# A change to a kernel

A Trainium2 kernel in raw Bass. Each change is traced through the code before it is run; then its result is given, and at the end why.

## The inputs

The reference program's inputs, by name, type and shape:

~~~text
L0_attn_hidden_states: float32 [4, 256, 512]
L0_attn_w_qkv: float32 [768, 512]
L0_attn_b_qkv: float32 [768]
L0_attn_w_dense: float32 [512, 512]
L0_attn_b_dense: float32 [512]
L0_ffn_k0: bool [512, 512]
L0_ffn_s0: float32 []
L0_ffn_k1: bool [512, 512]
L0_ffn_s1: float32 []
L0_ffn_k2: bool [512, 512]
L0_ffn_s2: float32 []
L1_attn_Wq: float32 [4096, 512]
L1_attn_Wk: float32 [1024, 512]
L1_attn_Wv: float32 [1024, 512]
L1_attn_Wo: float32 [512, 4096]
L1_attn_Wg: float32 [4096, 512]
L1_attn_Win: float32 [32, 512]
L1_attn_dt_bias: float32 [32]
L1_attn_A_log_bias: float32 [32]
L1_attn_gnorm_w: float32 [128]
L1_ffn_qweight: int32 [8, 512, 16]
L1_ffn_lut4: float32 [512, 16]
L1_ffn_lut8: float32 [512, 256]
L1_ffn_bias: float32 [512]
L2_attn_attn_qkvw: float32 [512, 1536]
L2_attn_attn_qkvb: float32 [1536]
L2_attn_attn_ow: float32 [512, 512]
L2_attn_attn_ob: float32 [512]
L2_ffn_weight: float32 [512, 512]
L2_ffn_bias: float32 [512]
L2_ffn_lora_A: float32 [3, 16, 512]
L2_ffn_lora_B: float32 [3, 512, 16]
L2_ffn_lora_start_indices: int32 [4]
L3_attn_wq: float32 [512, 512]
L3_attn_wk: float32 [512, 512]
L3_attn_wv: float32 [512, 512]
L3_attn_wo: float32 [512, 512]
L3_ffn_qweight: float32 [512, 512]
L3_ffn_scale: float32 [512, 1]
~~~

## The kernel

This version passes the check below. Parts that the changes do not touch are left out, as marked.

~~~python
from contextlib import ExitStack
import concourse.bass as bass
from concourse import mybir
F32 = mybir.dt.float32
F32R = mybir.dt.float32r
BF16 = mybir.dt.bfloat16
I32 = mybir.dt.int32
U8 = mybir.dt.uint8
ALU = mybir.AluOpType
ACT = mybir.ActivationFunctionType
AX = mybir.AxisListType
ENG = mybir.EngineType
P = 128
BATCH, SEQ, DIM = 4, 256, 512
KT = DIM // P
TT = SEQ // P
# ... lines 17 to 26 left out
LAYERS = ["l0f", "l0a", "l0f", "l1f", "l1a", "l1f", "l2f", "l2a", "l2f", "l3f", "l3a", "l3e"]
FFN = {"l0f", "l1f", "l2f", "l3f", "l3e"}
STEPS = {k: 4 for k in LAYERS}
STEPS["l1a"] = GROUPS * BATCH
SOFTMAX = {
    "l0a": dict(kv=8, causal=True, rope=0, scale=1.0 / 16.0),
    "l2a": dict(kv=32, causal=False, rope=None, scale=0.25),
    "l3a": dict(kv=32, causal=True, rope=1, scale=0.25),
}
for c in SOFTMAX.values():
# ... lines 37 to 45 left out
def _incs():
# ... lines 47 to 49 left out
    for n in ("xn", "lnT", "xh", "xT"):
        t[n] = {"init": 2, "l1a": (6, 0, 2), **{k: (0, 2, 0) for k in every}, "l3e": (0, 2, -2)}
    for n, k in (("mv", 1), ("rn", 1), ("rr", 1), ("xc", 2)):
        t[n] = {"l1a": (3 * k, 0, 0), **{f: (0, k, 0) for f in FFN}, "l3e": (0, k, -k)}
    for n in ("out", "res"):
        t[n] = {k: (0, 2, 0) for k in every + ["l1a"]}
# ... lines 56 to 61 left out
    t["nm"] = {s: (0, 4, 0) for s in soft if SOFTMAX[s]["causal"]}
    t["qe"] = {s: (0, 4 if SOFTMAX[s]["full"] else 3, 0) for s in soft if SOFTMAX[s]["rope"] is not None}
    t["qkv"] = {s: (0, len(SOFTMAX[s]["parts"]), 0) for s in soft}
    t["ve"] = {s: (0, SOFTMAX[s]["vuse"], 0) for s in soft}
    t["tf"] = {s: (0, 4 * SOFTMAX[s]["turns"], 0) for s in soft}
    t["te"] = {s: (0, 2 * SOFTMAX[s]["turns"], 0) for s in soft}
    t["td"] = {s: (0, 2 * SOFTMAX[s]["turns"], 0) for s in soft}
    for n, k in (("pq", 2), ("pk", 1), ("pg", 1), ("rq", 2), ("rk", 2), ("dex", 2), ("dsel", 1), ("ps", 3), ("mm", 3),
                 ("py", 2), ("ge", 2), ("gl", 1), ("ge1", 1), ("gt", 2), ("sq", 2), ("sqh", 2), ("ql", 2), ("pss", 2), ("lnb", 2), ("rs", 2), ("zz", 2), ("ff", 2),
                 ("fh", 2), ("fl", 2)):
        t[n] = {"l1a": (0, k, 0)}
    t["gb"] = {"l1a": (32, 32, 0)}
# ... lines 74 to 77 left out
def following(l, s):
    if l == len(LAYERS) - 1 and s >= 2:
# ... lines 80 to 82 left out
    return (l + 1, 0) if LAYERS[l + 1] in FFN or LAYERS[l + 1] == "l1a" else None
GATED_SLOT = (0, 2, 3, 1)
def has_norm(l, s):
    return l < len(LAYERS) - 1 or s < BATCH - 1
# ... lines 87 to 119 left out
for c in SOFTMAX.values():
# ... lines 121 to 130 left out
def layers(steps, pre):
    for l, kind in enumerate(LAYERS):
        pre(l)
        if kind == "l1a":
            steps["l1a"](l)
            continue
        if kind in SOFTMAX:
# ... lines 138 to 140 left out
class Ledger:
    def __init__(self, incs):
        self.incs, self.tally = incs, {}
    def start(self, name, layer):
        total = self.incs[name].get("init", 0)
        for k in LAYERS[:layer]:
# ... lines 147 to 149 left out
    def at(self, name, layer, step, k):
        a, b, _ = self.incs[name].get(LAYERS[layer], (0, 0, 0))
# ... lines 152 to 154 left out
    def behind(self, name, layer, k):
        a, b, _ = self.incs[name].get(LAYERS[layer], (0, 0, 0))
        return self.start(name, layer) + a + b * STEPS[LAYERS[layer]] + k
    def check(self):
        for name, by in self.incs.items():
            for l in [None, *range(len(LAYERS))]:
                if l is None:
                    want = by.get("init", 0)
                else:
                    a, b, c = by.get(LAYERS[l], (0, 0, 0))
                    want = a + b * STEPS[LAYERS[l]] + c
                got = self.tally.get((name, "init" if l is None else l), 0)
                assert want == got, (name, l, "table", want, "program", got)
def build(nc, dram, out, chains):
    ctx = ExitStack()
    with ctx:
# ... lines 171 to 174 left out
        S = {n: sem("s_" + n) for n in [*INCS, *(
            "x_first x_in ident consts facs pads cload u8load l1load wload0 wload1 wprep0 wprep1 wdq wdqT wdqE idx dtr winS tri sp1 spa gin gmm gready gtT gstore osto "
            "poolc dvec actc pec").split()]}
        led = Ledger(INCS)
        class Eng:
# ... lines 180 to 189 left out
            def norm(self, layer, n):
                self.to(layer, n, "norm" if LAYERS[layer] == "l1a" else "step")
            def value(self, name, k):
                if self.l is None:
                    return k
                if self.part == "norm":
                    return led.before(name, self.l, self.s * (led.incs[name]["l1a"][0] // 3) + k)
# ... lines 197 to 209 left out
            def sig(self, ins, name, n=1):
                ins.then_inc(S[name], n)
                kind = "init" if self.l is None else self.l
                led.tally[(name, kind)] = led.tally.get((name, kind), 0) + n
                return ins
# ... lines 215 to 249 left out
        fa = sb("fa", 10448)[:, :]
        ident = sb("ident", P)[:, :]
        ones = fa[:, 9216:9216 + P]
        identb = sb("identb", P, BF16)[:, :]
        masks = [sb(f"mask{i}", P, BF16)[:, :] for i in range(4)]
        ropes = sb("ropes", 2 * TT * 2 * HD)[:, :].rearrange("p (r t c d) -> p r t c d", r=2, t=TT, c=2)
        small = sb("small", 320)[:, :]
        mrow = sb("mrow", SEQ, F32R)[:, :]
        o = [0]
        def take(n):
            o[0] += n
            assert o[0] <= 10448, o
            return fa[:, o[0] - n:o[0]]
        class Views:
            def __init__(self, c, rings, ks_at, vv_at, ce_at, ln_at):
                cut = lambda at, n: fa[:, at:at + n]
                self.qT, self.kT = (r.rearrange("p (o h t) -> p o h t", o=4, t=SEQ) for r in rings)
                self.qs = cut(0, 2048).rearrange("p (t h c) -> p t h c", t=TT, h=HALF)
                self.ks = cut(ks_at, TT * c["kslots"] * STK).rearrange("p (t h c) -> p t h c", t=TT, c=STK)
                self.pt = cut(4096, 2048).rearrange("p (r n) -> p r n", r=4)
                n = TT * c["kv"] * VW
                self.vflat = [cut(vv_at + s * (n + VWIN - VW), n + VWIN - VW) for s in range(2)]
                self.vv = [v[:, 0:n].rearrange("p (t h c) -> p t h c", t=TT, c=VW) for v in self.vflat]
                self.ce, self.ln = cut(ce_at, 512), cut(ln_at, DIM)
# ... lines 274 to 279 stand in the diff
        ltmp = take(1024)
        lgb = take(1024)
        ldd = take(1024)
        ldx = take(512)
        lM = take(1536)
        lsg = take(1024)
        lrs = take(1024)
        lk = take(256)
        lv = take(256)
        lsq, ones_r = lM[:, 0:1024], mrow[:, 0:P]
        lrope = take(512).rearrange("p (c t) -> p c t", c=2)
        o2 = [0]
        def col(n, view=small):
            o2[0] += n
            assert o2[0] <= 320
            return view[:, o2[0] - n:o2[0]]
        stats = col(12).rearrange("p (t n) -> p t n", t=TT)
        mv = col(4).rearrange("p (t n) -> p t n", t=TT)
        nw = col(12).rearrange("p (a t) -> p a t", t=TT)
        fmv = col(8).rearrange("p (u t n) -> p u t n", u=2, t=TT)
        fnw = col(20).rearrange("p (u a t) -> p u a t", u=2, t=TT)
        facs = col(6)
# ... lines 302 to 317 left out
        PS = ctx.enter_context(nc.psum_tensor("PS", [P, 8, 512], F32))
# ... lines 319 to 332 left out
        wqkv = {k: pair(wC, 0, KT, c["wide"]) for k, c in SOFTMAX.items()}
        wo = {k: pair(wC, 2 * KT * c["wide"], KT, DIM) for k, c in SOFTMAX.items()}
# ... lines 335 to 340 left out
        spare = xn.rearrange("p t n -> p (t n)")
# ... lines 342 to 351 left out
        lraw = fa[:, 0:SEQ]
        lin = (rt[:, 0:SEQ], rt[:, SEQ:2 * SEQ])
        w1rows = [w1f[s][:, :, :].rearrange("p k (o n) -> p k o n", n=P) for s in range(2)]
        kbytes = fa[:, 2048:2048 + 3 * 512].bitcast(U8).rearrange("p (m k n) -> p m k n", m=3, k=KT)
        views = {
            "l0a": Views(SOFTMAX["l0a"], (rt, kT_l0a), 2048, 6144, 3584, 3072),
            "l2a": Views(SOFTMAX["l2a"], (rt, wB), 2048, 6144, 8864, 8352),
            "l3a": Views(SOFTMAX["l3a"], (rt, wA[:, 0:4096]), 2048, 6144, 8864, 8352),
        }
        by_tiles = lambda ap: ap.rearrange("p (t h d) -> p t h d", t=TT, d=HD)
        views["l0a"].qf, views["l0a"].kf = by_tiles(fa[:, 8768:9280]), by_tiles(dq[:, 5888:6144])
# ... lines 363 to 405 left out
                else:
                    E.need("qe", k + 1)
                    if part == "kv":
                        E.need("ve", 1)
            elif what == "c":
                E.need("td" if k % 2 else "te", k // 2 + 1)
            else:
                if what == "w":
                    E.wait(S["wdqE"], 2 * k + 2)
                    return
                name = {"m": "me", "x": "cn", "n": "xT", "o": "ol", "r": "res"}[what]
                E.need(name, k + 1)
        def dve_pre(E, dve):
            def softmax_pre(l):
                V = views[LAYERS[l]]
                for s in range(2):
                    dve.memset(V.vv[s][:, :, :, HD:VW], 1.0)
                    dve.memset(V.vflat[s][:, V.vflat[s].shape[1] - (VWIN - VW):], 0.0)
                E.link(dve.memset(fa[:, 0:2048], 0.0))
                E.link(dve.memset(V.ks.rearrange("p t h c -> p (t h c)"), 0.0))
                dve.memset(V.ks[:, :, :, 48:49], 1.0).then_inc(S["pads"], 1)
            def pre(l):
# ... lines 428 to 434 stand in the diff
                        E.link(dve.tensor_reduce(lcnt[:, 8 + b:9 + b], lcnt[:, 4:8], AX.X, ALU.add))
                    E.link(dve.tensor_scalar(lmask, lcnt[:, 8:12], rnum, None, ALU.is_equal))
                if l == 3:
                    dve.wait_ge(S["l1load"], 48)
                    E.link(dve.tensor_copy(winh, winr))
                    dve.tensor_tensor(winl, winr, f32(winh), ALU.subtract).then_inc(S["winS"], 1)
                if l == 7:
                    E.need_layer("gb", 4)
                    E.need_layer("res", 6)
                    softmax_pre(l)
                if l == 10:
                    E.need_layer("res", 9)
                    softmax_pre(l)
            return pre
        def pe_pre(E, pe):
            def pre(l):
                if l == 1:
                    pe.wait_ge(S["consts"], 2)
                if l == 3:
                    pe.wait_ge(S["wdqE"], 8)
                if l in WREADY:
                    chunks_ready(pe, done[WREADY[l]])
# ... lines 457 to 461 left out
        def scaled_chunks(name, pr):
            src = dram[name]
            h, l = (v.rearrange("p k n -> p (k n)") for v in pr)
            return [(src[:, 2 * c:2 * c + 512], "scaled", h[:, c:c + 256], l[:, c:c + 256]) for c in range(0, h.shape[1], 256)]
        def bias_chunks(name, view):
            n = dram[name].shape[0]
            return [(dram[name][c:c + 512].partition_broadcast(P), "bias", view[:, c:c + 512], None) for c in range(0, n, 512)]
# ... lines 469 to 524 left out
        def _(sp):
            E = Eng(sp, None)
            def maxima_rows(l, b, ks=range(4)):
                V = views[LAYERS[l]]
# ... lines 529 to 533 left out
            for b in range(BATCH):
                sp.dma_start(x[:, 2 * b:2 * b + 2, :], dram["x"][b].rearrange("(t p) d -> p t d", p=P)).then_inc(S["x_in" if b else "x_first"], 16)
                if b == 0:
                    sp.dma_start(fa[:, 2048:2048 + 3 * 512].bitcast(I32), dram["k_l0f"]).then_inc(S["u8load"], 16)
# ... lines 538 to 567 left out
        def _(pool):
# ... lines 569 to 578 left out
            E.link(pool.memset(ident, 0.0))
            pool.affine_select(out=ident, in_=ident, compare_op=ALU.not_equal, fill=1.0, base=0,
                               pattern=[[-1, P]], channel_multiplier=1).then_inc(S["ident"], 1)
# ... lines 582 to 590 left out
            def prepare(ch, slot, landed, n):
# ... lines 592 to 597 left out
                if kind == "bias":
# ... lines 599 to 615 left out
            def newton(l, n):
                u = n % 2
                v, y, a, r, mu = (fnw[:, u, i, :] for i in range(5))
                E.norm(l, n)
                E.need("mv", 1)
                E.need("xn", -2)
                E.sig(pool.tensor_scalar(mu, fmv[:, u, :, 0], -1.0, None, ALU.mult), "rn")
                for i in range(3):
                    E.link(pool.tensor_tensor(a, y, y, ALU.mult))
                    E.link(pool.tensor_tensor(a, a, v, ALU.mult))
                    E.link(pool.tensor_scalar(a, a, -0.5, 1.5, ALU.mult, ALU.add))
                    if i < 2:
                        E.link(pool.tensor_tensor(y, y, a, ALU.mult))
                E.sig(pool.tensor_tensor(r, y, a, ALU.mult), "rr")
# ... lines 630 to 634 left out
                        at = masks[i][32 * r:32 * (r + 1), :]
                        ins = pool.affine_select(out=at, in_=at, compare_op=ALU.is_ge, fill=MASKED, base=-by * 32 * ((r - i) % 4),
                                                 pattern=[[by, P]], channel_multiplier=-by)
                        if (i, r) != (3, 3):
                            E.link(ins)
                ins.then_inc(S["consts"], 1)
            for n in range(4):
                newton(0, n)
                if n == 3:
                    causal_masks()
                straight("l0a", (0, 5, 10, 11)[n], (5, 10, 11, 13)[n])
            straight("b1f")
            for ot in range(4):
                pool.wait_ge(S["idx"], ot + 1)
                acc = dqacc[ot % 2]
                if ot >= 2:
                    pool.wait_ge(S["wdqT"], ot - 1)
                E.link(pool.tensor_scalar(acc, idx[:, ot, :], 0.0, lut[:, ot, 0:1], ALU.is_equal, ALU.mult))
                for c in range(1, 16):
                    E.link(pool.tensor_scalar(dqtmp, idx[:, ot, :], float(c), lut[:, ot, c:c + 1], ALU.is_equal, ALU.mult))
                    ins = pool.tensor_tensor(acc, acc, dqtmp, ALU.add)
                    if c < 15:
# ... lines 657 to 667 stand in the diff
                E.link(pool.memset(tri, 1.0))
                ins = pool.affine_select(out=tri, in_=tri, compare_op=ALU.is_ge, fill=0.0, base=base, pattern=[[by, P]],
                                         channel_multiplier=-by)
                if tri is upto:
                    E.link(ins)
            ins.then_inc(S["tri"], 1)
            newton(3, 1)
            E.need_layer("res", 2)
            straight("k0")
            newton(3, 2)
            newton(3, 3)
            for n in range(3):
                newton(4, n)
            straight("b2f")
            L = 4
            E.link(pool.memset(ones, 1.0))
            E.link(pool.tensor_copy(ones_r, ones))
            def lows(step):
                E.to(L, step)
                for c in range(TT):
                    E.need("sqh", c + 1)
                    at = slice(c * 512, (c + 1) * 512)
# ... lines 690 to 729 left out
                        weights(g, step - (3 if g else 2), "pq", 2, 3)
                    if g == GROUPS - 1 and b > 1:
                        straight("b2a", 2 * b - 3, 2 * b - 2)
                    if step:
                        rests(step - 1)
                    if b == 1 and g % 2:
                        weights(g - 1, step - 2, "out", 2, 13)
                    if b == BATCH - 1:
                        weights(g, step, "pg", 1, 5)
                    if g == GROUPS - 1 and 0 < b < BATCH - 1:
                        straight("b2a", 2 * b - 2, 2 * b - 1)
            for g in range(GROUPS):
                group(g)
            lows(GROUPS * BATCH - 1)
            newton(5, 0)
            rests(GROUPS * BATCH - 1)
            E.need_layer("res", 4)
            for n in range(1, 8):
                newton(5 + n // 4, n % 4)
                straight("l2f", LOADS_L2F[n - 1], LOADS_L2F[n])
                straight("l2a", LOADS_L2A[n - 1], LOADS_L2A[n])
# ... lines 751 to 759 stand in the diff
                straight("l3a", n, n + 1)
            for n in range(3):
                newton(11, n)
        @block.scalar
        def _(act):
            E = Eng(act, "actc")
            E.begin()
            def ln_hi(slot, bank=6):
                for t in range(TT):
                    E.need("lnT", t + 1)
                    E.sig(act.activation(xT(slot, 0)[:, :, t * P:(t + 1) * P],
                                         PS[:, bank + t, :].rearrange("p (k n) -> p k n", k=KT), ACT.Copy), "xh")
            def centre(l, n):
                u, nb = n % 2, (n + 1) % BATCH
                E.norm(l, n)
# ... lines 775 to 790 stand in the diff
                    centre(*following(l, b))
            def l0f(l):
                def hidden(b, m):
                    full, raw_, hi = (("h1", "h1r", "h1h"), ("h2", "h2r", "h2h"))[m]
                    E.to(l, b)
                    for j in range(2):
                        E.need(full, j + 1)
                        raw = hraw[:, m, j * 512:(j + 1) * 512]
                        E.need(("h1l", "h2l")[m], j - 1)
                        bank = 2 * pair_of(l, m) + j
                        E.sig(act.activation(raw, PS[:, bank, :], ACT.Relu, scale=scl[:, m:m + 1]), raw_)
                        E.sig(act.activation(hid[:, m, 0, 2 * j:2 * j + 2, :].rearrange("p k t -> p (k t)"), PS[:, bank, :], ACT.Relu,
# ... lines 803 to 809 stand in the diff
                    ln_hi((b + 1) % 2)
                    next_norm(l, b)
                    hidden(b, 1)
            def ffn(l):
                first_norm(l)
                for b in range(BATCH):
                    if LAYERS[l] == "l2f":
                        E.to(l, b)
                        E.need("lt", 1)
                        E.need("tm", 0)
                        E.sig(act.activation(lraw, PS[:, 4 + b % 2, 0:SEQ], ACT.Copy, scale=lmask[:, b:b + 1]), "lr")
# ... lines 821 to 827 stand in the diff
            def softmax(l):
                c, V = SOFTMAX[LAYERS[l]], views[LAYERS[l]]
                cols = 384 if c["causal"] else 512
                act.wait_ge(S["pads"], 1 + [1, 7, 10].index(l))
                def exps(slot):
                    b, i = divmod(slot, 16)
                    E.to(l, b)
                    for j in range(2):
                        E.need("s2f", 2 * i + j + 1)
                        if j == 0:
                            E.need("pv", 4 * (i // 2))
                        E.sig(act.activation(V.pt[:, 2 * (i % 2) + j, 0:cols], PS[:, j, 0:cols], ACT.Exp, scale=c["scale"]), "pt")
                def evict_values(slot):
                    b, i = divmod(slot, 16)
                    E.to(l, b)
                    E.need("pv", 2 * i + 2)
                    E.need("ct", i // 4)
                    E.sig(act.activation(V.ce, PS[:, 6, :], ACT.Copy), "ce")
                def heads_of(b, hh, k, bank):
                    E.to(l, b)
                    E.need("tf", 2 * c["turns"] * hh)
                    src = source(V, c, hh, k, bank)
                    copies = range(2) if k and not c["full"] else [None]
                    for at, name in ((0, "sh"), (16 if k else 32, "sd")):
                        for a_ in copies:
                            ins = act.activation(stacks(V, c, k, at, a_).bitcast(F32R), src, ACT.Copy)
                        E.sig(ins, name)
                def project(b, k, bank):
                    part = c["parts"][k]
                    E.to(l, b)
                    if part[0] == "v":
                        t = int(part[1])
                        E.need("qkv", k + 1)
                        E.sig(act.activation(V.vv[b % 2][:, t, :, 0:HD], PS[:, bank, :].rearrange("p (h d) -> p h d", d=HD), ACT.Copy), "ve")
                        return
                    E.need(*(("qkv", k + 1) if c["rope"] is None else ("qe", k + 1)))
                    if part == "kv":
                        E.sig(act.activation(V.vv[b % 2][:, :, :, 0:HD], PS[:, bank, :].rearrange("p (t a h d) -> p t a h d", t=TT, a=2, d=HD)[:, :, 1],
                                             ACT.Copy), "ve")
# ... lines 867 to 869 left out
                def work(what, b, k):
                    bank = work_bank(c, what, b, k)
                    E.to(l, b)
                    if what == "p":
                        project(b, k, bank)
                    elif what == "c" and k % 2 == 0:
                        dst, view = turned_to(V, c, k)
                        E.need("tf", k + 1)
                        E.sig(act.activation(dst, view(PS[:, bank, :]), ACT.Copy), "te")
                    elif what == "m":
                        E.need("mt", k + 1)
                        E.need("mr", 32 * k)
                        E.sig(act.activation(mrow[0:8, :], PS[0:8, bank, 0:SEQ], ACT.Copy), "me")
                    elif what == "w":
                        act.wait_ge(S["wdqT"], k + 1)
                        act.activation(w1rows[0][:, :, k, :], PS[:, bank, :].rearrange("p (k n) -> p k n", k=KT), ACT.Copy).then_inc(S["wdqE"], 1)
                    elif what in ("n", "o"):
                        slot = (b + 1) % 2 if what == "n" else out_slot(b)
                        if what == "n" and not c["full"] and b >= 2:
                            E.to(l, b - 2)
                            E.need("out", 2)
                            E.to(l, b)
                        E.need(*(("lnT", k + 1) if what == "n" else ("ot", k + 1)))
                        E.sig(act.activation(xT(slot, 0)[:, :, k * P:(k + 1) * P], PS[:, bank, :].rearrange("p (k n) -> p k n", k=KT),
                                             ACT.Copy), "xh" if what == "n" else "oh")
# ... lines 895 to 900 stand in the diff
                        evict_values(slot - 7)
                    for what, b, k in extras(c, slot - 1):
                        if turns_first(what, k):
                            work(what, b, k)
                    for what, b, k in extras(c, slot):
                        if not turns_first(what, k):
                            work(what, b, k)
                    if not c["full"] and slot % 16 == 2 and 0 <= slot < 64:
                        heads_of(slot // 16, 1, 1, None)
            def l1a(l):
                E.to(l, 0, "pre")
                for j in range(3):
                    scaled(l, j)
                    ln_hi(GATED_SLOT[j + 1])
                    if j < 2:
                        centre(l, j + 1)
                act.wait_ge(S["sp1"], 1)
                E.link(act.activation(s3, s2, ACT.Exp, scale=-1.0))
                act.activation(s4, s3, ACT.Ln, bias=1.0).then_inc(S["spa"], 1)
                act.wait_ge(S["l1load"], 48)
                act.activation(aneg, dtb[:, 1, :], ACT.Exp).then_inc(S["spa"], 1)
                act.wait_ge(S["gready"], 1)
# ... lines 923 to 931 left out
                def norm(step):
                    E.to(l, step)
                    for c in range(TT):
                        E.need("fl", 0)
                        E.need("pss", c + 1)
                        E.sig(act.activation(lrs[:, c * 512:(c + 1) * 512], PS[:, 3 + c, :], ACT.Ln, scale=1.0 / LD, bias=epscol), "lnb")
                    for c in range(TT):
                        E.need("lnb", c + 1)
                        E.sig(act.activation(lrs[:, c * 512:(c + 1) * 512], lrs[:, c * 512:(c + 1) * 512], ACT.Exp, scale=-0.5), "rs")
                def his(step):
                    E.to(l, step)
                    for c in range(TT):
                        E.need("ff", c + 1)
                        E.sig(act.activation(fcol(0, c), lrs[:, c * 512:(c + 1) * 512], ACT.Copy), "fh")
                def group(g, first_group):
                    def decay(b):
                        E.to(l, g * BATCH + b)
                        E.need("dsel", 1)
                        for t in range(TT):
                            for h in range(GH):
                                at = (t * GH + h) * P
                                ins = act.activation(ldd[:, at:at + P], ldd[:, at:at + P], ACT.Exp, bias=gs_[:, 2 * b + t, h:h + 1])
# ... lines 954 to 963 left out
                    def gate(b):
# ... lines 965 to 967 left out
                        for j in range(2):
                            E.sig(act.activation(gview(j), PS[:, 3 + j, :].rearrange("p (h c i) -> p h c i", h=2, c=TT),
                                                 ACT.Exp, scale=-1.0), "ge")
                        E.need("ge", 2)
                        E.sig(act.activation(lsg, lsg, ACT.Ln, bias=1.0), "gl")
                        E.need("gl", 1)
                        E.sig(act.activation(lsg, lsg, ACT.Exp, scale=-1.0), "ge1")
# ... lines 975 to 978 left out
                        for c in range(TT):
                            E.need("sq", c + 1)
                            E.sig(act.activation(sqh[:, c * 512:(c + 1) * 512], lsq[:, c * 512:(c + 1) * 512], ACT.Copy), "sqh")
# ... lines 982 to 996 left out
            act.wait_ge(S["ident"], 1)
            act.activation(identb, ident, ACT.Copy)
# ... lines 999 to 1002 left out
            layers(dict(l0f=l0f, ffn=ffn, softmax=softmax, l1a=l1a), pre=lambda l: None)
        @block.vector
        def _(dve):
            E = Eng(dve, "dvec")
            E.begin()
            def ln_moments(nb):
                for t in range(TT):
                    ins = dve.bn_stats(stats[:, t, :], x[:, xt(nb, t), :])
# ... lines 1011 to 1014 left out
            def ln_rows(nb):
# ... lines 1016 to 1023 left out
                for t in range(TT):
                    E.sig(dve.tensor_scalar(xn[:, t, :], x[:, xt(nb, t), :],
                                            mv[:, t, 0:1], y[:, t:t + 1], ALU.subtract, ALU.mult), "xn")
# ... lines 1027 to 1034 left out
                    E.need("out", t + 1)
                    xs = x[:, xt(b, t), :]
                    if factor is None:
                        ins = dve.tensor_tensor(xs, PS[:, banks[t], :], xs, ALU.add)
                    else:
                        ins = dve.scalar_tensor_tensor(xs, PS[:, banks[t], :], factor, xs, ALU.mult, ALU.add)
                    E.sig(ins, "res")
            def moments(l, n):
                u, nb = n % 2, (n + 1) % BATCH
                made = (l if n < BATCH - 1 else l + 1) - 1
                if made >= 0:
                    E.to(made, STEPS[LAYERS[made]] - BATCH + nb)
                    E.need("res", 2)
                E.norm(l, n)
                E.need("rr", -1)
                for t in range(TT):
                    ins = dve.bn_stats(stats[:, t, :], x[:, 2 * nb + t, :])
                E.link(ins)
                for t in range(TT):
                    ins = dve.bn_aggr(fmv[:, u, t, :], stats[:, t, :])
                E.link(ins)
                v, y = fnw[:, u, 0, :], fnw[:, u, 1, :]
# ... lines 1057 to 1063 stand in the diff
                    moments(*following(l, b))
            def gather(l, nb):
                if nb:
                    E.to(l - 1, nb)
                    E.need("res", 2)
                else:
                    E.to(l, 1)
                    E.need("res", 0)
                for t in range(TT):
                    ins = dve.bn_stats(stats[:, t, :], x[:, 2 * nb + t, :])
                E.link(ins)
                for t in range(TT):
                    ins = dve.bn_aggr(amv[:, max(nb - 1, 0), t, :], stats[:, t, :])
                E.link(ins)
            def l0f(l):
                def hidden(b, m):
                    raw_, hi, lo = (("h1r", "h1h", "h1l"), ("h2r", "h2h", "h2l"))[m]
                    E.to(l, b)
                    for j in range(2):
                        E.need(raw_, j + 1)
                        E.need(hi, j + 1)
                        E.sig(dve.tensor_tensor(hid[:, m, 1, 2 * j:2 * j + 2, :].rearrange("p k t -> p (k t)"),
# ... lines 1086 to 1103 left out
                if LAYERS[l + 1] in SOFTMAX:
# ... lines 1105 to 1108 left out
            def ffn(l):
                first_norm(l)
                for b in range(BATCH):
                    if LAYERS[l] == "l2f":
# ... lines 1113 to 1117 left out
                    if (l, b) == (3, BATCH - 1):
                        moments(l + 1, 1)
                    E.to(l, b)
                    if has_norm(l, b):
                        ln_lo((b + 1) % 2)
                    if b == BATCH - 1 and l < len(LAYERS) - 1 and LAYERS[l + 1] in SOFTMAX:
# ... lines 1124 to 1158 left out
            def softmax(l):
                c, V = SOFTMAX[LAYERS[l]], views[LAYERS[l]]
# ... lines 1161 to 1184 left out
                def norm(b, t):
# ... lines 1186 to 1190 left out
                    E.sig(dve.tensor_scalar(V.ln, x[:, 2 * ((b + 1) % BATCH) + t, :], amv[:, i, t, 0:1], anw[:, 1, i, t:t + 1],
                                            ALU.subtract, ALU.mult), "xn")
# ... lines 1193 to 1239 left out
                def work(what, b, k):
# ... lines 1241 to 1249 left out
                        dve.wait_ge(S["wdqE"], 2 * k + 1)
                        dve.tensor_tensor(w1rows[1][:, :, k, :], PS[:, bank, :].rearrange("p (k n) -> p k n", k=KT),
                                          f32(w1rows[0][:, :, k, :]), ALU.subtract).then_inc(S["wdqE"], 1)
                    elif what in ("n", "o"):
                        slot = (b + 1) % 2 if what == "n" else out_slot(b)
                        E.need("xh" if what == "n" else "oh", k + 1)
                        E.sig(dve.tensor_tensor(xT(slot, 1)[:, :, k * P:(k + 1) * P], PS[:, bank, :].rearrange("p (k n) -> p k n", k=KT),
                                                f32(xT(slot, 0)[:, :, k * P:(k + 1) * P]), ALU.subtract), "xT" if what == "n" else "ol")
                    elif what == "x":
                        E.need("ct", k + 1)
                        E.need("ot", 0)
                        E.need("cn", k)
                        pc = PS[:, bank, :].rearrange("p (t h c) -> p t h c", t=TT, c=VWIN)
                        r4 = rcp.rearrange("p t (h a) -> p t h a", a=1)
                        E.link(dve.reciprocal(r4, pc[:, :, :, HD:VW]))
                        E.sig(dve.tensor_tensor(xn[:, :, k * P:(k + 1) * P].rearrange("p t (h d) -> p t h d", d=HD), pc[:, :, :, 0:HD],
                                                r4.broadcast_to([P, TT, 8, HD]), ALU.mult), "cn")
                    elif what == "r":
                        E.need("out", k + 1)
                        E.sig(dve.tensor_tensor(x[:, 2 * b + k, :], PS[:, bank, :], x[:, 2 * b + k, :], ALU.add), "res")
                gathers = {-5: 3, 45: 0}
# ... lines 1271 to 1276 stand in the diff
                    for what, nb, k in extras(c, slot - 1):
                        if what == "p" and sums_late(k):
                            rotated_sum(nb, k)
                    if c["rope"] is not None and i in late and 0 <= b + late[i][0] < BATCH:
                        rests(b + late[i][0], late[i][1])
                    for w in extras(c, slot):
                        work(*w)
                    if slot in gathers:
                        gather(l, gathers[slot])
                    if -4 <= slot < 0 or 46 <= slot < 50:
                        roots(3 if slot < 0 else 1, (slot + 4) % 50)
                    if i in norms and 0 <= b < BATCH:
                        norm(b, norms.index(i))
            def l1a(l):
                moments(l, 2)
                for j in range(3):
                    E.norm(l, j)
                    ln_lo(GATED_SLOT[j + 1])
                dve.wait_ge(S["dtr"], 1)
                v3 = lambda ap: ap.rearrange("p (t h) -> p t h", h=HEADS)
                b3 = lambda ap: ap.broadcast_to([P, 8, HEADS])
# ... lines 1298 to 1319 left out
                def scaled(step):
                    E.to(l, step)
                    E.need("gt", 2)
                    for c in range(TT):
                        E.need("sq", c + 1)
                        z = lsg[:, c * 512:(c + 1) * 512]
                        E.sig(dve.scalar_tensor_tensor(z, PS[:, 6 + c, :], gcol, z, ALU.mult, ALU.mult), "zz")
# ... lines 1327 to 1336 left out
                def group(g, i):
# ... lines 1338 to 1389 left out
                    for b in range(BATCH):
# ... lines 1391 to 1411 left out
                        scaled(step)
# ... lines 1413 to 1423 left out
                moments(l + 1, 0)
# ... lines 1425 to 1437 left out
            layers(dict(l0f=l0f, ffn=ffn, softmax=softmax, l1a=l1a), pre=dve_pre(E, dve))
        @block.tensor
        def _(pe):
            E = Eng(pe, "pec")
            E.begin()
            def ln_T(bank=6):
                for t in range(TT):
                    E.need("xn", t + 1)
                    for k in range(KT):
                        ins = pe.transpose(PS[:, bank + t, k * P:(k + 1) * P], xn[:, t, k * P:(k + 1) * P], ident)
                    E.sig(ins, "lnT")
            def product(dst, terms, begun=False):
                for i, (a, b_) in enumerate(terms):
                    ins = pe.matmul(dst, a, b_, start=(i == 0 and not begun), stop=(i == len(terms) - 1), skip_group_check=True)
                return ins
            def rows(slot, t, w, c0, n, bias=None, ks=KT):
                r = [(xT(slot, a)[:, k, t * P:(t + 1) * P], w[b_][:, k, c0:c0 + n])
                     for k in range(ks) for a, b_ in ((0, 0), (1, 0), (0, 1))]
                return r + ([(ones65[0:65, :], bias[0:65, :])] if bias is not None else [])
            def norm_T(l, n):
                E.norm(l, n)
                for t in range(TT):
# ... lines 1460 to 1466 stand in the diff
                    if l == 0 and b == 0:
                        pe.wait_ge(S["wdq"], m + 1)
                    E.to(l, b)
                    for ft in range(KT):
                        src = (lambda k, s: xT(b % 2, s)[:, k, :]) if m == 0 else (lambda k, s: hid[:, 0, s, k, :])
                        ins = product(PS[:, 2 * pair_of(l, m) + ft // 2, (ft % 2) * SEQ:(ft % 2 + 1) * SEQ],
                                      [(w0f[m][:, k, ft * P:(ft + 1) * P], src(k, s)) for k in range(KT) for s in range(2)])
                        if ft % 2:
                            E.sig(ins, ("h1", "h2")[m])
                def output(b):
                    E.to(l, b)
                    if l == 0 and b == 0:
                        pe.wait_ge(S["wdq"], 3)
                    E.need("h2l", 2)
                    E.need("res", 0)
                    for t in range(TT):
                        E.sig(product(PS[:, 4 + t, :], [(hid[:, 1, s, k, t * P:(t + 1) * P], w0f[2][:, k, :])
                                                        for k in range(KT) for s in range(2)]), "out")
                for b in range(BATCH):
                    E.to(l, b)
                    E.need("xT", 0)
                    if b == 0:
# ... lines 1489 to 1499 left out
            def begin_next(l, n):
# ... lines 1501 to 1504 left out
                if LAYERS[l + 1] == "l0f":
# ... lines 1506 to 1513 left out
                for i in range(4 * n, min(4 * n + 4, 2 * BEGUN)):
                    t, j = divmod(i, BEGUN)
                    a, b_ = rows(0, t, weights_of[LAYERS[l + 1]], 0, DIM)[j]
                    pe.matmul(PS[:, 2 + t, :], a, b_, start=(j == 0), stop=False, skip_group_check=True)
            def ffn(l):
                kind = LAYERS[l]
                w = weights_of[kind]
                bias = {"l1f": bias_l1f, "l2f": bias_l2f, "l3f": None, "l3e": None}[kind]
                for b in range(BATCH):
                    u = b % 2
                    E.to(l, b)
                    if b or LAYERS[l - 1] != "l1a":
                        E.need("res", 0 if b == 0 and LAYERS[l - 1] not in FFN else -2)
# ... lines 1527 to 1530 left out
                    for t in range(TT):
                        E.to(l, b)
                        E.need("xT", t - 1)
                        begun = b == 0 and LAYERS[l - 1] not in FFN
                        terms = rows(u, t, w, 0, DIM, bias)[BEGUN if begun else 0:]
# ... lines 1536 to 1542 left out
                        if t == 0 and kind != "l2f" and has_norm(l, b):
                            if b == 0 and LAYERS[l - 1] == "l1a":
                                E.need("res", 0)
                            norm_T(l, b)
            def softmax(l):
                c, V, w = SOFTMAX[LAYERS[l]], views[LAYERS[l]], wqkv[LAYERS[l]]
                bias = None if LAYERS[l] == "l3a" else bias_attn
# ... lines 1550 to 1557 left out
                def project(b, k):
# ... lines 1559 to 1561 left out
                    if part[0] == "v":
                        t = int(part[1])
                        ins = product(PS[:, bank, :], rows(b % 2, t, w, 1024, DIM, None if bias is None else bias[:, 1024:1024 + DIM]))
                    else:
                        c0 = {"q": 0, "k": DIM}[part[0]] + (0 if part == "kv" else int(part[1]) * 256)
                        for t in range(TT):
                            ins = product(PS[:, bank, t * 256:(t + 1) * 256],
                                          rows(b % 2, t, w, c0, 256, None if bias is None else bias[:, c0:c0 + 256]))
                    E.sig(ins, "qkv")
                def stacked(b, k):
# ... lines 1572 to 1576 left out
                    for n in range(4):
# ... lines 1578 to 1583 left out
                        ins = pe.transpose(PS[:, bank, n * P:(n + 1) * P], stack[:, t, 2 * pair:2 * pair + 2, :].rearrange("p h c -> p (h c)"),
                                           ident)
                    E.sig(ins, "tf")
                def turned(what, b, k):
                    bank = take(what, b, k)
                    if what == "w":
                        pe.wait_ge(S["wdq"], 3 + k + 1)
                        for n in range(KT):
                            ins = pe.transpose(PS[:, bank, n * P:(n + 1) * P], dqacc[k % 2][:, n * P:(n + 1) * P], ident)
                        ins.then_inc(S["wdqT"], 1)
                    elif what == "m":
# ... lines 1595 to 1597 left out
                        for t in range(TT):
                            ins = pe.transpose(PS[0:8, bank, t * P:(t + 1) * P], nm[:, k % 2, t, :], ident)
                        E.sig(ins, "mt")
                    elif what == "x":
                        E.need("ce", k + 1)
                        for t in range(TT):
                            for a_ in range(2):
                                ins = pe.transpose(PS[:, bank, (2 * t + a_) * P:(2 * t + a_ + 1) * P],
                                                   V.ce[:, a_ * SEQ + t * P:a_ * SEQ + (t + 1) * P], ident)
                        E.sig(ins, "ct")
                    elif what == "n":
                        E.need("xn", k + 1)
                        for n in range(KT):
                            ins = pe.transpose(PS[:, bank, n * P:(n + 1) * P], V.ln[:, n * P:(n + 1) * P], ident)
                        E.sig(ins, "lnT")
                    else:
                        E.need("cn", 4)
                        for n in range(KT):
                            ins = pe.transpose(PS[:, bank, n * P:(n + 1) * P], xn[:, k, n * P:(n + 1) * P], ident)
                        E.sig(ins, "ot")
                def outputs(b, t):
                    bank = take("r", b, t)
                    E.need("ol", 2)
                    bo = None if bias is None else bias[:, c["wide"]:c["wide"] + DIM]
                    E.sig(product(PS[:, bank, :], rows(out_slot(b), t, wo[LAYERS[l]], 0, DIM, bo)), "out")
# ... lines 1623 to 1712 left out
            def l1a(l):
# ... lines 1714 to 1723 left out
                def decay_sums():
# ... lines 1725 to 1731 left out
                    for c in range(2):
                        ins = pe.transpose(PS[:, 6, 256 + c * P:256 + (c + 1) * P], gT[:, c, :], ident)
# ... lines 1734 to 1833 left out
                for t in range(TT):
                    E.need("xT", 2)
                    for j, (a, b_) in enumerate(rows(0, t, weights_of[LAYERS[l + 1]], 0, DIM)[:BEGUN]):
# ... lines 1837 to 1841 left out
            layers(dict(l0f=l0f, ffn=ffn, softmax=softmax, l1a=l1a), pre=pe_pre(E, pe))
# ... lines 1843 to 1858 left out
    I = {k: np.asarray(v) for k, v in inputs.items()}
# ... lines 1860 to 1917 left out
~~~

## The check

Each version is built for the chip and then run in the instruction-level simulator with its race detector on. The run must end, and the outputs must be finite and agree with the reference within bounds. A version can fail by a data race, a semaphore race, a deadlock, NaN or inf, wrong values, a read of memory that it has not written, or a refusal by the build. The simulator fills memory that was never written with NaN and refuses most reads of bytes that still belong to an earlier tile.

## Change 1, to the kernel above

~~~diff
--- before.py
+++ after.py
@@ -274,6 +274,10 @@
                 self.qf = self.kf = self.tmp = None
         xn = fa[:, 9424:10448].rearrange("p (t n) -> p t n", t=TT)
         xnb = (xn, fa[:, 7168:8192].rearrange("p (t n) -> p t n", t=TT))
+        def normed(l, n):
+            if n == 0 and l and LAYERS[l - 1] in SOFTMAX:
+                return fa[:, 2048:3072].rearrange("p (t n) -> p t n", t=TT)
+            return xnb[n % 2]
         hraw = fa[:, 0:2 * 1024].rearrange("p (a n) -> p a n", a=2)
         o[0] = 0
         lq = take(1024)
@@ -428,7 +432,7 @@
                 if l == 1:
                     E.need_layer("res", 0)
                     softmax_pre(l)
-                if l == 2:
+                if l == 3:
                     E.link(dve.tensor_copy(lcnt[:, 0:4], lst.bitcast(I32)))
                     for b in range(BATCH):
                         E.link(dve.tensor_scalar(lcnt[:, 4:8], lcnt[:, 0:4], float(b), None, ALU.is_le))
@@ -657,11 +661,13 @@
                         E.link(ins)
                 ins.then_inc(S["wdq"], 1)
                 pool.wait_ge(S["wdq"], 3 + ot + 1)
+            newton(2, 0)
             E.need_layer("res", 1)
             for dst, src in ((winr, dram["win"]), (dtb, dram["dtb"]), (lrope, dram["lrope"])):
                 pool.dma_start(dst, src).then_inc(S["l1load"], 16)
             for n in range(4):
-                newton(2, n)
+                if n:
+                    newton(2, n)
                 straight("g0", 4 * n, 4 * n + 4 if n < 3 else None)
             newton(3, 0)
             for tri, by, base in ((upto, 1, 0), (behind, -1, -1)):
@@ -751,9 +757,11 @@
             E.to(7, BATCH - 1)
             E.need("qkv", 6)
             straight("l3q")
+            newton(8, 0)
             E.need_layer("res", 7)
             for n in range(4):
-                newton(8, n)
+                if n:
+                    newton(8, n)
                 straight("l3f", 2 * n, 2 * n + 2)
             for n in range(4):
                 newton(9, n)
@@ -775,16 +783,16 @@
                 E.need("rn", 1)
                 E.need("lnT", -2)
                 for t in range(TT):
-                    E.sig(act.activation(xnb[u][:, t, :], x[:, 2 * nb + t, :], ACT.Identity, bias=fnw[:, u, 4, t:t + 1]), "xc")
+                    E.sig(act.activation(normed(l, n)[:, t, :], x[:, 2 * nb + t, :], ACT.Identity, bias=fnw[:, u, 4, t:t + 1]), "xc")
             def scaled(l, n):
                 u = n % 2
                 E.norm(l, n)
                 E.need("rr", 1)
                 for t in range(TT):
                     E.need("xc", t + 1)
-                    E.sig(act.activation(xnb[u][:, t, :], xnb[u][:, t, :], ACT.Copy, scale=fnw[:, u, 3, t:t + 1]), "xn")
+                    E.sig(act.activation(normed(l, n)[:, t, :], normed(l, n)[:, t, :], ACT.Copy, scale=fnw[:, u, 3, t:t + 1]), "xn")
             def first_norm(l):
-                if l == 0 or LAYERS[l - 1] not in FFN:
+                if l == 0 or LAYERS[l - 1] == "l1a":
                     centre(l, 0)
             def next_norm(l, b):
                 if following(l, b):
@@ -803,7 +811,7 @@
                                              scale=scl[:, m:m + 1]), hi)
                 first_norm(l)
                 for b in range(BATCH):
-                    if has_norm(l, b):
+                    if has_norm(l, b) and (b or not l):
                         scaled(l, b)
                     hidden(b, 0)
                     E.to(l, b)
@@ -821,7 +829,8 @@
                         E.sig(act.activation(lin[0], PS[:, 4 + b % 2, 0:SEQ], ACT.Copy, scale=lmask[:, b:b + 1]), "lh")
                     if not has_norm(l, b):
                         continue
-                    scaled(l, b)
+                    if b or LAYERS[l - 1] not in SOFTMAX:
+                        scaled(l, b)
                     E.to(l, b)
                     ln_hi((b + 1) % 2)
                     next_norm(l, b)
@@ -895,6 +904,9 @@
                 def turns_first(what, k):
                     return what == "p" and c["rope"] is not None and c["parts"][k][0] != "v"
                 for slot in range(FIRST_SLOT, LAST_SLOT):
+                    if slot == 72:
+                        centre(l + 1, 0)
+                        scaled(l + 1, 0)
                     if LAG <= slot < LAG + 64:
                         exps(slot - LAG)
                     if slot % 4 == 2 and 10 <= slot <= 70:
@@ -1057,7 +1069,7 @@
                 E.link(dve.tensor_scalar(v, fmv[:, u, :, 1], EPS, None, ALU.add))
                 E.sig(dve.tensor_scalar(y.bitcast(I32), v.bitcast(I32), -0.5, MAGIC, ALU.mult, ALU.add), "mv")
             def first_norm(l):
-                if l == 0 or LAYERS[l - 1] in SOFTMAX:
+                if l == 0:
                     moments(l, 0)
             def next_norm(l, b):
                 if following(l, b):
@@ -1271,6 +1283,8 @@
                 late = {12: (1, 0), 13: (1, 1), 4: (0, 2), 5: (0, 3)} if c["full"] else {12: (1, 0), 13: (1, 1), 4: (0, 3), 5: (0, 2)}
                 norms = (3, 4) if c["full"] else (4, 6)
                 for slot in range(FIRST_SLOT, LAST_SLOT):
+                    if slot == 68:
+                        moments(l + 1, 0)
                     b, i = divmod(slot, 16)
                     if 0 <= slot < 64:
                         maxima(slot)
@@ -1460,7 +1474,7 @@
                     E.need("xn", t + 1)
                     E.need("xT", t - 1)
                     for k in range(KT):
-                        ins = pe.transpose(PS[:, 6 + t, k * P:(k + 1) * P], xnb[n % 2][:, t, k * P:(k + 1) * P], ident)
+                        ins = pe.transpose(PS[:, 6 + t, k * P:(k + 1) * P], normed(l, n)[:, t, k * P:(k + 1) * P], ident)
                     E.sig(ins, "lnT")
             def l0f(l):
                 def hidden(b, m):
~~~

### Trace

1. Hunks in order.
 - `normed(l, n)`: for n == 0 after a softmax layer it returns fa[2048:3072], otherwise `xnb[n % 2]`.
 - DVE `pre`: the lcnt/lmask chain moves from l == 2 to l == 3.
 - Pool: newton(2,0) moves ahead of `need_layer("res",1)`, with n = 1..3 left in the loop.
 - Pool: newton(8,0) likewise moves ahead of `need_layer("res",7)`.
 - ACT: `centre` and `scaled` use `normed`, and `first_norm` runs only for l == 0 or after l1a.
 - ACT: l0f skips scaled(2,0), and ffn skips scaled(l,0) after softmax.
 - ACT softmax: slot 72 runs centre(l+1,0) and scaled(l+1,0).
 - DVE: `first_norm` runs only for l == 0, and softmax slot 68 runs moments(l+1,0).
 - PE: `norm_T` reads `normed`.
 Semaphores touched: mv, rn, rr, xc, xn.

2. Which layers? LAYERS is 0 l0f, 1 l0a, 2 l0f, 3 l1f, 4 l1a, 5 l1f, 6 l2f, 7 l2a, 8 l2f, 9 l3f, 10 l3a, 11 l3e. Softmax layers are 1, 7, 10, so the moved norms are (2,0), (8,0), (11,0).
 - DVE: `moments` leaves the heads of 2, 8, 11 and returns at slot 68 of 1, 7, 10, one each.
 - ACT centre: the old test `not in FFN` covered 2, 8, 11 and 5. Layer 5 stays through `== "l1a"`.
 - ACT scaled: in l0f, `(b or not l)` keeps (0,0) and drops (2,0). In ffn, (8,0) and (11,0) drop and (5,0) stays.
 Each is made exactly once.

3. Does the ledger count match? `sig` tallies under `self.l`. `moments`, `centre` and `scaled` all call `E.norm(l, n)` with the new layer, so increments are tallied under 2, 8 or 11 as before. `Ledger.check` sees the same totals.

4. Does the changed `E.l` leak into later softmax work? On ACT after slot 72, `exps`, `evict_values`, `heads_of` and `work` each begin with `E.to(l, b)`. On DVE after slot 68, `maxima` is limited to slot < 64, `gathers` holds -5 and 45, and `roots` ends at 49. What remains is `work`, whose opening lines are left out. It serves different b values per call and uses relative `E.need`, so it must position itself even in the passing version.

5. Is fa[2048:3072] free at slot 72? `V.ks = cut(ks_at, ...)` with ks_at = 2048 holds the key stacks. For l0a, `ln` starts at 3072 and `ce` at 3584. `qs` is 0:2048 and `pt` starts at 4096. So the overlap is with ks. The last printed ACT write is `heads_of(3,1,1)` at slot 50. The PE "tf" transposes read them.
 Just before, at slot 70 (70 % 4 == 2), ACT runs evict_values(63): b = 3, i = 15, `E.need("pv", 32)`. That is the last value product of batch 3. It needs scores from all the turned keys, so it follows every tf transpose of the layer. The Trainium skill's TensorE page says MATMULs start and complete in program order, so this wait covers those reads. Any DVE low parts in ks were written before those transposes read them. The write is ordered.

6. Who overwrites the region before PE reads it? In layer 2, `hraw` is fa[0:2048] and ends at the boundary. xnb[1] is 7168:8192. In layer 8, `lraw` is fa[0:256]. The next ks memset is `softmax_pre(10)` behind `need_layer("res", 9)`, long after the layer 8 transposes. l1a's `ldd` (3072:4096) and `lgb` (2048:3072) belong to layer 4. The Pool DMA for lrope goes to 8704:9216 (1024*4+512+1536+1024+1024+256+256 = 8704). The places of winr and dtb are left out, and they are loaded in layer 2 after res of layer 1. This stays open, with nothing printed against it.

7. Old xn buffer: n = 2 is now its first user in layer 2. `centre(2,2)` needs lnT -2, so norm_T of (2,0) is done, and on PE that follows the "ot" transposes that read xn. DVE's cn writes precede those. Ordered. The n = 1 buffer is unchanged. With the new place, (2,0) may overlap the "cn"/"ot" tail of batch 3 without touching xn.

8. Inputs of the early moments: for (2,0), nb = 1, made = 1, `E.to(1, 4-4+1)`, need res 2: the residual of batch 1, finished well before slot 68. x[:, 2:4] is not rewritten until layer 2 step 1. `stats` is shared with gather, whose last use is slot 45, closed by `E.link`. `fmv[:,0]` and fnw rows 0 and 1 were last read by newton(0,2). `E.need("rr",-1)` at norm(2,0) is 4-1 = 3, exactly after it. For layer 8 the same holds with newton(6,2), and for layer 11 with newton(9,2).

9. newton(2,0) writes mu and r in fnw[:,0], last read by centre/scaled(0,2). `E.need("xn",-2)` at the start of layer 2 lies later than those. Its input comes through mv. Fine.

10. Semaphore race on xn? Layer 1's last xn increments are DVE `norm(3, t)`, at slots up to 48+6 = 54. ACT's xn for (2,0) follows rn, which follows mv, which DVE signals at slot 68, after those increments. So no wait on layer 1's xn can be met by the new ones. mv stays on DVE, rn/rr on Pool, xc on ACT.

11. Deadlock: ACT at slot 72 waits rn, then rr, from Pool. Pool must be at newton(2,0). Before it is the dequant loop, where ot = 2, 3 wait wdqT 1 and 2. Those PE transposes are extras of layer 1, and their slots are left out. A deadlock would need k = 0 or 1 to be placed behind an ACT action after slot 72. The loop waits on neither wdqE nor a later residual. newton(2,0) is now ahead of `need_layer("res",1)`, which otherwise would close a cycle: res of batch 3 needs ACT's xh/oh copies after 72. The move is exactly what avoids it.
 For layer 7, newton(8,0) precedes `need_layer("res",7)`. Before it stand `need("qkv",6)` of batch 3, done before slot 72, and `straight("l3q")`. For layer 10, newton(11,0) follows newton(9,*) and the straight loads, with no printed wait on res of 10. DVE slot 68 waits only for things already done.

12. lmask at l == 3: its printed reader is ACT in l2f, layer 6 first, through later DVE-derived waits. The chain needs lst and rnum, whose storage is left out. The later point precedes the reader. winh and winl follow it in the same pre, unaffected.

13. PE at layer 2, 8, 11 step 0: `norm_T` waits `xn` t+1 and reads `normed(l,0)`, the same 1024 columns ACT wrote. ACT's centre and scaled use the same function, with `xc` t+1 between them. The shape [P, 2, 512] matches. Layer 4 has l1f before it, so `normed(4,0)` is `xnb[0]`, consistent with any direct xn use there.

14. Weighing: no certain fault was met. The riskiest access is ACT's write to fa[2048:3072] at slot 72 over the key stacks, closed by `E.need("pv", 2 * i + 2)` in evict_values(63). Residual risk is the hidden place of winr/dtb and the hidden slots of the "w" extras. The forecast is a pass.

Verdict before the run: it passes the check (chance of passing: 77 in 100).

### Result

The version passed the check.

## Why change 1 passed

A near version failed with a data race:

~~~text
RaceCondition: Single-core race (core 0)
WRITE(fa) without proper synchronization with prior op WRITE(fa) which is Activation instruction #316, but this WRITE is only synchronized with Activation instructions through #313.
Prior Instruction I-3623 : ACT Activation wait:S[s_xc]>=9 out=[dt.float32@fa_set+9424:[[10448, 128], [1, 512]]] in=[dt.float32@fa_set+9424:[[10448, 128], [1, 512]], 0, dt.float32@small_set+42:[[320, 128], [1, 1]], 0] func=ActivationFunctionType.Copy  update:S[s_xn]++1
[cut]
~~~

From that version to this one:

~~~diff
--- before.py
+++ after.py
@@ -275,4 +275,8 @@
         xn = fa[:, 9424:10448].rearrange("p (t n) -> p t n", t=TT)
         xnb = (xn, fa[:, 7168:8192].rearrange("p (t n) -> p t n", t=TT))
+        def normed(l, n):
+            if n == 0 and l and LAYERS[l - 1] in SOFTMAX:
+                return fa[:, 2048:3072].rearrange("p (t n) -> p t n", t=TT)
+            return xnb[n % 2]
         hraw = fa[:, 0:2 * 1024].rearrange("p (a n) -> p a n", a=2)
         o[0] = 0
@@ -780,5 +784,5 @@
                 E.need("lnT", -2)
                 for t in range(TT):
-                    E.sig(act.activation(xnb[u][:, t, :], x[:, 2 * nb + t, :], ACT.Identity, bias=fnw[:, u, 4, t:t + 1]), "xc")
+                    E.sig(act.activation(normed(l, n)[:, t, :], x[:, 2 * nb + t, :], ACT.Identity, bias=fnw[:, u, 4, t:t + 1]), "xc")
             def scaled(l, n):
                 u = n % 2
@@ -787,5 +791,5 @@
                 for t in range(TT):
                     E.need("xc", t + 1)
-                    E.sig(act.activation(xnb[u][:, t, :], xnb[u][:, t, :], ACT.Copy, scale=fnw[:, u, 3, t:t + 1]), "xn")
+                    E.sig(act.activation(normed(l, n)[:, t, :], normed(l, n)[:, t, :], ACT.Copy, scale=fnw[:, u, 3, t:t + 1]), "xn")
             def first_norm(l):
                 if l == 0 or LAYERS[l - 1] == "l1a":
@@ -1471,5 +1475,5 @@
                     E.need("xT", t - 1)
                     for k in range(KT):
-                        ins = pe.transpose(PS[:, 6 + t, k * P:(k + 1) * P], xnb[n % 2][:, t, k * P:(k + 1) * P], ident)
+                        ins = pe.transpose(PS[:, 6 + t, k * P:(k + 1) * P], normed(l, n)[:, t, k * P:(k + 1) * P], ident)
                     E.sig(ins, "lnT")
             def l0f(l):
~~~

The likeliest break was the destination of the early norm. ACT now runs `centre(l + 1, 0)` and `scaled(l + 1, 0)` at slot 72, while the softmax tail still uses `xn`: DVE's "x" work writes `xn[:, :, k * P:(k + 1) * P]` (signal `cn`), and PE's "ot" transposes read it.

The near version kept `xnb[0]`, which is `xn`. Its message names an ACT Copy at fa+9424 that waits `s_xc` >= 9. Layer 0 gives 4 x 2 = 8 and layer 1 gives none, so 9 is `scaled(2, 0)` with t = 0. The later unordered WRITE(fa) is cut off. Likely it is a DVE `cn` write of the last batch, since its printed waits (`ct`, `ot`, `cn`) include none on this norm's xn.

The passing version sends n == 0 after a softmax layer to `fa[:, 2048:3072]`, in `centre`, `scaled` and `norm_T` alike. Those columns held key stacks. `evict_values(63)` at slot 70 waits `E.need("pv", 2 * i + 2)`, i = 15, so pv 32 of batch 3. PE matmuls complete in program order (the Trainium skill, TensorE page), so the stack transposes ahead of those value products are done before ACT writes.

The rule is the race detector's, from the message: overlapping writes by two engines need a wait between them.

On a chip. No chip run of this version is shown, and a pass in the simulator leaves that open.

The trace in hindsight. Step 7 decided it: the early norm overlaps the `cn`/`ot` tail "without touching xn". Step 5 closed the new buffer with pv 32. Step 14 ranked only the key-stack overlap as riskiest, although the near run shows `xn` was the place that broke.

One slip, in step 11: "res of batch 3 needs ACT's xh/oh copies". The printed `outputs` waits `ol`, which comes from `oh`; no printed wait there involves `xh`. The cycle argument stands on `oh`, though its slots are left out.

Steps 6, 11 and 12 left open the places of `winr` and `dtb`, the slots of the "w" extras and the storage of `lst`. Step 4 inferred that DVE `work` positions itself. The pass settles these for the simulator only.

To carry over. When a norm is moved into the tail of the preceding layer, check its destination against everything that tail still writes and reads there, and find the wait that frees whichever buffer replaces it.
